# A change to a kernel

A Trainium2 kernel in raw Bass. Each change is traced through the code before it is run; then its result is given, and at the end why.

## The inputs

From the reference program:

~~~python
kernel_name = 'mk_gnn_resnorm_d2_gnn_r8_cd8d7b'
~~~

The reference program's inputs, by name, type and shape:

~~~text
x: float32 [1250, 1024]
src: int32 [40000]
dst: int32 [40000]
edge_type_2: int32 [40000]
L0_gnn_ln_weight: float32 [1024]
L0_gnn_W_rel: float32 [2, 1024, 286]
L0_gnn_W_root: float32 [1024, 286]
L0_gnn_conv_bias: float32 [286]
L0_gnn_wo_weight: float32 [286, 1024]
L1_gnn_ln_in_g: float32 [1024]
L1_gnn_ln_in_b: float32 [1024]
L1_gnn_W1: float32 [1024, 512]
L1_gnn_b1: float32 [512]
L1_gnn_W2: float32 [512, 256]
L1_gnn_b2: float32 [256]
L1_gnn_layer_Wa: float32 [3, 256, 256]
L1_gnn_layer_ba: float32 [3, 256]
L1_gnn_layer_Wb: float32 [3, 256, 256]
L1_gnn_layer_bb: float32 [3, 256]
L1_gnn_layer_ng: float32 [3, 256]
L1_gnn_layer_nb: float32 [3, 256]
L1_gnn_Wd1: float32 [256, 512]
L1_gnn_bd1: float32 [512]
L1_gnn_Wd2: float32 [512, 1024]
L1_gnn_bd2: float32 [1024]
L1_gnn_out_g: float32 [1024]
L1_gnn_out_b: float32 [1024]
~~~

## The kernel

This version passes the check below. Parts that the changes do not touch are left out, as marked.

~~~python
from contextlib import ExitStack
import concourse.bass as bass
from concourse import mybir
ALU = mybir.AluOpType
ACT = mybir.ActivationFunctionType
AX = mybir.AxisListType
F32 = mybir.dt.float32
F32R = mybir.dt.float32r
F16 = mybir.dt.float16
BF16 = mybir.dt.bfloat16
I32 = mybir.dt.int32
N, D, E = 1250, 1024, 40000
P = 125
T = N // P
PM = P // 16 * 16
KD = D // 128
R, F = 2, 286
FW = 3 * F
FH = FW // 2
# ... lines 20 to 25 stand in the diff
LOW = 128
G = E // (P * J)
GP = G + 4
W = 11
NW = -(-N // W)
C = T * W
ND = N + 24
H1, HB, L = 512, 256, 3
K1, K2 = H1 // 128, HB // 128
SPAN = 16
ROUND = 1.5 * 2 ** 18
UG = KD + 1
PIECES = ((0, 1), (1, 2), (2, 4), (4, 6), (6, 8))
C0, CS = 374, 300
CH = [(0, 250), (250, 500), (750, 500)]
LAG = 3
CUT = 416
EPS0, EPS = 1e-6, 1e-5
def graph_kernel(nc, x, src, dst, typ, ln_w, w_rel, w_root, conv_b, wo, g_in, b_in, w1, b1, w2, b2,
                 wa, ba, wb, bb, ng, nb, wd1, bd1, wd2, bd2, g_out, b_out, out):
    with ExitStack() as ctx:
        top = [16512]
        def at(off, name, shape, dt):
            return nc.alloc_sbuf_tensor_at(name, shape, dt, offset=off)
        def size(shape, dt):
            n = 2 if dt in (F16, BF16) else 4
# ... lines 52 to 60 left out
        (adj, ident, eps0, epsc, xt, bign, rs0, zero, rc), base = stack(top[0], [
            ("adj", [P, R, T, ND], F32R), ("ident", [128, 128], F32), ("eps0", [P, 1], F32),
            ("epsc", [P, 1], F32), ("xt", [P, D], F32), ("bign", [1, 2], I32), ("rs0", [P, 1], F32), ("zero", [P, 1], F32), ("rc", [P, 2, 2], F32)])
        y_base = base
        (y_hi, y_lo, y_root), base = stack(base, [
            ("y_hi", [P, T, YH], F32R), ("y_lo", [P, T, 2 * F], F32R), ("y_root", [P, T, F], F32)])
        lo_base = y_base + size([P, T, YH], F32R)
        y_f = at(lo_base, "y_f", [P, T, 2 * F], F32)
        (junk1,), end = stack(lo_base + 8 * 4 * 2 * F, [("junk1", [P, D], F32)])
        assert end <= base - size([P, T, F], F32)
        (src_i, dst_i, typ_i, e_code, e_mark, bounds, lnw8, iota_r), end = stack(base - size([P, T, F], F32), [
            (n, [G, J * P], d) for n, d in (("src_i", I32), ("dst_i", I32), ("typ_i", I32), ("e_code", F32), ("e_mark", F32))] + [
            ("bounds", [G, 2 * H], F32), ("lnw8", [KD, 128], F32), ("iota_r", [128, 128], F32)])
        assert end <= base
        (e_low, e_blk, gaps, ends), end = stack(lo_base + 4 * 4 * 2 * F, [
            ("e_low", [G, J * P], F32), ("e_blk", [G, J * P], F32), ("gaps", [1, 480], F32), ("ends", [1, 2, H * G], F32)])
        assert end <= lo_base + 8 * 4 * 2 * F
        p1 = base
        (w_all, xn, xnT, oh_low, oh_code, iota_c, iota_l, iota_i, edge, farC, codeF, lnw,
         mini, miniF, small1, signs), end1 = stack(p1, [
             ("w_all", [128, KD, FW], F32), ("xn", [P, D], F32), ("xnT", [128, KD, P], F32),
             ("oh_low", [P, 2, H, LOW, JH], BF16), ("oh_code", [P, 2, H, R * C, JH], BF16),
             ("iota_c", [P, R * C, JH], F16), ("iota_l", [P, LOW, JH], F16), ("iota_i", [128, 1], F32),
             ("edge", [P, 2, GP, J], F16), ("farC", [P, GP, J], F32),
             ("codeF", [P, GP, J], F16), ("lnw", [128, KD], F32),
             ("mini", [1, GP * H], I32), ("miniF", [1, GP * H], F32), ("small1", [P, 8], F32), ("signs", [1, 8], F32)])
# ... lines 87 to 93 stand in the diff
        def x_of(v):
            return (xt, xn)[v]
        def x1(t):
            return x1_first[:, t] if t < 6 else x1_rest[:, t - 6] if t < 9 else xt[:]
        adj1 = top[0] + size([P, T, ND], F32)
        adj1_end = top[0] + size([P, R, T, ND], F32)
        (w1_s, w2_s, xh, hT, r1T), end3 = stack(adj1, [
            ("w1_s", [128, KD, H1], F32), ("w2_s", [128, K1, HB], F32), ("xh", [P, 2, D], F32),
            ("hT", [128, KD, 2 * P], F32), ("r1T", [128, K1, 2 * P], F32)])
        (rT, wd1_s, wd2_s, nb_b, wb_s), end = stack(adj1, [
            ("rT", [128, K2, N], F32), ("wd1_s", [128, K2, H1], F32), ("wd2_s", [128, K1, D], F32),
            ("nb_b", [P, L, HB], F32), ("wb_s", [128, K2, HB], F32)])
        z_base = max(end, end3)
        (zT,), end = stack(z_base, [("zT", [128, K2, N], F32)])
        assert end <= adj1_end, (end, adj1_end)
        adj_x = at(top[0], "adj_x", [P, R, T, ND], F32)
        (dT, h3T, x_bo, s5, ot), end5 = stack(top[0], [
            ("dT", [128, K1, 2 * P], F32), ("h3T", [128, K2, 2 * P], F32), ("x_bo", [P, 2, D], F32),
            ("s5", [P, 2, D], F32), ("ot", [P, 2, D], F32)])
        assert end5 <= adj1
        (h, wa_s, h_hi, h_lo, zt, st4, small4, mv4, mv5, sd5, rs5, tl), end4 = stack(y_base, [
            ("h", [P, T, HB], F32), ("wa_s", [128, K2, HB], F32), ("h_hi", [P, T, HB], F32R),
            ("h_lo", [P, T, HB], F32R), ("zt", [P, 5, HB], F32),
            ("st4", [P, 2, 6], F32), ("small4", [P, 8], F32), ("mv4", [P, 2, 2], F32),
            ("mv5", [P, 2, 4], F32), ("sd5", [P, 2, 4], F32), ("rs5", [P, 2, 4], F32), ("tl", [P, 8], F32)])
        assert end4 <= root_base, (end4, root_base)
        (w5, junk), end = stack(y_base + size([P, T, HB], F32) + size([128, K2, HB], F32) + size([128, K1, 2 * P], F32), [
            ("w5", [P, 2, D], F32), ("junk", [P, D], F32)])
# ... lines 122 to 125 left out
        wo_base = root_base + size([P, 9, D], F32)
        (bd2_b, go_b, bo_b, bb_b, ng_b), end5b = stack(wo_base, [
            ("bd2_b", [P, D], F32), ("go_b", [P, D], F32), ("bo_b", [P, D], F32),
            ("bb_b", [P, L, HB], F32), ("ng_b", [P, L, HB], F32)])
        assert end5b <= wo_base + size([P, 3, D], F32) + size([P, F], F32) + size([P, 5, F], F32)
        pb = ctx.enter_context(nc.psum_tensor("banks", [128, 8, 512], F32))
# ... lines 132 to 137 left out
        def spread(a):
            return a.rearrange("(o d) -> o d", o=1).broadcast_to([P, a.shape[0]])
        x_t, out_t = tiled(x), tiled(out)
        lnw_in, consts_in, x_in = sem("lnw_in"), sem("consts_in"), sem("x_in")
# ... lines 142 to 149 left out
        wo_in, w2_in, wab_in, wd_in, rows_in, fin_in = (sem("wo_in"), sem("w2_in"), sem("wab_in"),
# ... lines 151 to 164 left out
        agg_mm, root_b, cnt_max, cnt_rcp, rel0_added, pre_elu, neg_part, elu_parts, elu_done = (
            sem(n) for n in ("agg_mm", "root_b", "cnt_max", "cnt_rcp", "rel0_added", "pre_elu",
                             "neg_part", "elu_parts", "elu_done"))
        adj_sum, adj_self, yT_ps, yT_copied, wo_mm, res_done, res_stats, res_mv = (
            sem(n) for n in ("adj_sum", "adj_self", "yT_ps", "yT_copied", "wo_mm", "res_done",
# ... lines 170 to 201 left out
        def load_w(eng, q):
            ks = slice(*PIECES[q])
            part = slice(ks.start * 128, ks.stop * 128)
            eng.dma_start(w_all[:, ks, 0:F], w_root[part].rearrange("(k p) f -> p k f", p=128)).then_inc(w_in[q], 16)
            for r in range(R):
                eng.dma_start(w_all[:, ks, (r + 1) * F:(r + 2) * F],
                              w_rel[r, part].rearrange("(k p) f -> p k f", p=128)).then_inc(w_in[q], 16)
        def zeros(n):
            return zero[:, 0:1].rearrange("p (a b) -> p a b", a=1).broadcast_to([P, T, n])
        @block.sync
        def _(sp):
            def load_x(t, v):
                for rows in row_parts:
                    sp.dma_start(x_of(v)[rows], x_t[t][rows]).then_inc(xs_in[v], 16)
            load_x(0, 0)
            sp.dma_start(lnw8[:], ln_w.rearrange("(k p) -> k p", p=128)).then_inc(lnw_in, 16)
            for q in range(len(PIECES)):
                load_w(sp, q)
            load_x(1, 1)
            with sp.Fori(0, T // 2 - 1) as i:
                for v in range(2):
                    sp.wait_ge(xnT_ps, i * 4 + 2 * v + 2)
                    sp.wait_ge(xn_sq, i * 2 + v + 1)
                    for rows in row_parts:
                        sp.dma_start(x_of(v)[rows], x_t[bass.ds(i * 2 + v + 2, 1), rows].rearrange("o p d -> (o p) d")).then_inc(xs_in[v], 16)
            sp.wait_ge(xnT_ps, 2 * T - 2)
            sp.wait_ge(xn_sq, T - 1)
            for rows in row_parts:
                sp.dma_start(xt[rows], x_t[0][rows]).then_inc(x_in, 16)
            sp.wait_ge(adj_done, 1)
# ... lines 232 to 240 stand in the diff
                for rows in row_parts:
                    sp.dma_start(xt[rows], x_t[t][rows]).then_inc(x_in, 16)
            for t in range(1, T - 1):
                next_x(t)
                if t <= len(vectors):
                    a, d = vectors[t - 1]
                    with nc.allow_non_contiguous_dma(reason="vectors onto the partitions, 4 bytes each"):
                        sp.dma_start(a[:], column(d)).then_inc(consts_in, 16)
            sp.dma_start(b2_b[:], spread(b2)).then_inc(consts_in, 16)
            sp.wait_ge(agg_mm, T)
            sp.wait_ge(adj_sum, T)
            for f in range(K1):
                cols = slice(f * 128, (f + 1) * 128)
                sp.dma_start(w1_s[:, :, cols], w1[:, cols].rearrange("(k p) f -> p k f", p=128)).then_inc(w1_in[f], 16)
                if f == 1:
                    next_x(T - 1)
            sp.dma_start(w2_s[:], w2.rearrange("(k p) f -> p k f", p=128)).then_inc(w2_in, 16)
            def weights_of(i):
                sp.dma_start(wb_s[:], wb[i].rearrange("(k p) f -> p k f", p=128)).then_inc(wab_in, 16)
                with nc.allow_non_contiguous_dma(reason="a vector onto the partitions, 4 bytes each"):
                    sp.dma_start(ba_c[:], column(ba[i])).then_inc(wab_in, 16)
            def spread_rows(a, d):
                sp.dma_start(a[:], d.rearrange("l d -> (l d)").rearrange("(o d) -> o d", o=1)
# ... lines 264 to 270 stand in the diff
            spread_rows(ng_b, ng)
            sp.wait_ge(h_mm, 1 + T)
            weights_of(0)
            spread_rows(nb_b, nb)
            sp.dma_start(wd1_s[:], wd1.rearrange("(k p) f -> p k f", p=128)).then_inc(wd_in, 16)
            sp.dma_start(wd2_s[:], wd2.rearrange("(k p) f -> p k f", p=128)).then_inc(wd_in, 16)
            for i in range(1, L):
                sp.wait_ge(wb_mm, T * i)
                sp.dma_start(wa_s[:], wa[i].rearrange("(k p) f -> p k f", p=128)).then_inc(wab_in, 16)
                weights_of(i)
            for t in range(T - 1):
                sp.wait_ge(f_done, t + 1)
                for rows in row_parts:
                    sp.dma_start(out_t[t][rows], ot[rows, t % 2]).then_inc(out_done[t % 2], 16)
            sp.wait_ge(f_done, T)
            rows, rest = row_parts
            sp.dma_start(out_t[T - 1][rows, CUT:D], ot[rows, (T - 1) % 2, CUT:D]).then_inc(out_done[(T - 1) % 2], 16)
            sp.wait_ge(half_done, 1)
            sp.dma_start(out_t[T - 1][rest], ot[rest, (T - 1) % 2]).then_inc(out_done[(T - 1) % 2], 16)
            for u in range(2):
                sp.wait_ge(out_done[u], 32 * T // 2)
            sp.wait_ge(out_half, 16)
        @block.gpsimd
        def _(pool):
            pool.iota(iota_r[:], [[1, 128]], base=0, channel_multiplier=0,
# ... lines 296 to 301 left out
            for c0 in (0, YH - 2):
                pool.tensor_scalar(y_hi[:, :, c0:c0 + 2], zero[:, 0:1].rearrange("p (a b) -> p a b", a=1).broadcast_to([P, T, 2]),
                                   1.0, None, ALU.add).then_inc(ones_set, 1)
            for t in range(T):
                pool.wait_ge(y_copied, 1 + t + 1)
                pool.tensor_tensor(y_lo[:, t], y_f[:, t], y_hi[:, t, 2:2 + 2 * F], ALU.subtract).then_inc(y_split, 1)
            def second_norm(t):
# ... lines 309 to 311 left out
                pool.tensor_scalar(xh[:, t % 2], x1(t), small2[:, 2, t:t + 1], small2[:, 3, t:t + 1],
# ... lines 313 to 316 left out
            def with_bd2(t):
                pool.wait_ge(xh_ready, t + 1)
                pool.tensor_tensor(x1(t), x1(t), bd2_b[:], ALU.add).then_inc(xb_done, 1)
# ... lines 320 to 332 left out
            with pool.Fori(1, L) as i:
# ... lines 334 to 338 left out
            for t in range(T):
                if t >= 2:
                    pool.wait_ge(o_res, t - 1)
                pool.tensor_tensor(x_bo[:, t % 2], x1(t), bo_b[:], ALU.add).then_inc(xo_done, 1)
        @block.scalar
        def _(act):
# ... lines 345 to 351 left out
            def root_of(t, v):
                act.wait_ge(xn_sq, t + 1)
                act.activation(small1[:, 2 + v:3 + v], small1[:, v:v + 1], ACT.Sqrt, bias=eps0[:, 0:1],
                               scale=1.0 / D).then_inc(xn_sd, 1)
# ... lines 356 to 361 left out
            def evacuate(t, v):
# ... lines 363 to 367 left out
                act.activation(root, pb[0:P, 2 + 2 * v, 0:F], ACT.Copy, scale=rstd)
                act.activation(hi[:, 2:2 + FA], pb[0:P, 2 + 2 * v, F:FH], ACT.Copy, scale=rstd)
                act.activation(hi[:, 2 + FA:2 + 2 * F], pb[0:P, 3 + 2 * v, 0:FH], ACT.Copy, scale=rstd)
                whole = y_f[:, bass.ds(t, 1)].rearrange("p o f -> p (o f)")
                act.activation(whole[:, 0:FA], pb[0:P, 2 + 2 * v, F:FH], ACT.Copy, scale=rstd)
                act.activation(whole[:, FA:2 * F], pb[0:P, 3 + 2 * v, 0:FH], ACT.Copy, scale=rstd).then_inc(y_copied, 1)
            def tile_of_1(t, v, uses, last, cleared=None):
# ... lines 375 to 377 left out
                if not last:
# ... lines 379 to 394 left out
            act.copy(lnw[:], pb[:, 4, 480:480 + KD]).then_inc(lnw_set, 1)
            act.wait_ge(lnw_set, 1)
            act.wait_ge(xnT_ps, 1)
            weigh(0)
            act.wait_ge(xnT_ps, 2)
            weigh(1)
            squares(0, 0)
            root_of(0, 0)
            act.wait_ge(small_set, 3)
            filled(0, slice(0, C0), C0).then_inc(adj_zero, 1)
            act.wait_ge(codes_ready, 1)
            act.copy(farC[:, 0:G], pb[0:P, 1, 0:J * G].rearrange("p (j g) -> p g j", j=J)).then_inc(far_copied, 1)
            act.wait_ge(xnT_ps, 3)
            act.wait_ge(proj_mm, 1 + 1)
            weigh(0)
            squares(1, 1)
            root_of(1, 1)
            evacuate(0, 0)
            with act.Fori(0, T // 2 - 2) as i:
                tile_of_1(i * 2 + 1, 1, i * 32 + 64, False, i * CS + C0)
                tile_of_1(i * 2 + 2, 0, i * 32 + 64, False, i * CS + C0)
            for t in (T - 3, T - 2):
                tile_of_1(t, t % 2, 32 * ((t + 1) // 2) + 32, False)
            tile_of_1(T - 1, 1, None, True)
            def elu_parts_of(t):
# ... lines 420 to 430 stand in the diff
            def first_norm(t):
                act.wait_ge(ln1_shift, t + 1)
                act.activation(x1(t), x1(t), ACT.Identity, scale=small2[:, 0, t:t + 1],
                               bias=small2[:, 1, t:t + 1]).then_inc(x1_ready, 1)
            def second_sd(t):
                act.wait_ge(x1_mv, t + 1)
                act.activation(small2[:, 2, t:t + 1], mv[:, t, 3:4], ACT.Sqrt, bias=epsc[:, 0:1]).then_inc(ln2_sd, 1)
            def weigh_first(c):
                act.wait_ge(r1_mm, 1 + c * K1)
                act.wait_ge(xhT_ps, c * 4 + 1)
                for i in range(4):
                    ins = act.activation(hT[:, i, 0:P], pb[:, 0, i * P:(i + 1) * P], ACT.Identity,
                                         scale=g_c[:, i:i + 1], bias=b_c[:, i:i + 1])
                ins.then_inc(hT_lo, 1)
            def relus_of_3(c, blocks):
                for f in blocks:
                    if f == 0:
                        act.wait_ge(h_mm, 1 + c * 2)
                    act.wait_ge(r1_mm, 1 + c * K1 + f + 1)
                    act.activation(r1T[:, f], pb[:, 4 + f % 2, 0:2 * P],
                                   ACT.Relu, bias=b1_c[:, f:f + 1]).then_inc(r1_done, 1)
            elu_parts_of(0)
            for t in range(1, T):
                turned(t - 1)
                if t > 1:
                    first_norm(t - 2)
                elu_parts_of(t)
                if t < T - 1:
                    if t > 1:
# ... lines 460 to 466 stand in the diff
            second_sd(T - 3)
            first_norm(T - 2)
            relus_of_3(0, [0])
            first_sd(T - 1)
            second_sd(T - 2)
            first_norm(T - 1)
            relus_of_3(0, [1])
            second_sd(T - 1)
            relus_of_3(0, range(2, K1))
            def high_part(t, made):
                act.wait_ge(h_done, 1 + made)
                act.copy(h_hi[:, t], h[:, t]).then_inc(hi_done, 1)
            for c in range(1, T // 2):
                weigh_first(c)
                for t in (2 * c - 2, 2 * c - 1):
                    high_part(t, t + 1)
                relus_of_3(c, range(K1))
            for t in (T - 2, T - 1):
                high_part(t, t + 1)
            def z_copies(i):
                for c, (c0, n) in enumerate(CH):
                    act.wait_ge(z_mm, i * 3 + c + 1)
                    act.copy(zT[:, 0, c0:c0 + n], pb[:, c, 0:n]).then_inc(z_lo, 1)
            def relus_of_a(i, c):
                c0, n = CH[c]
                for f in range(K2 if c == 2 else 1):
                    act.wait_ge(wa_mm, i * 6 + 2 * c + f + 1)
                    act.activation(rT[:, f, c0:c0 + n], pb[:, 3 * f + c, 0:n], ACT.Relu,
                                   bias=ba_c[:, f:f + 1]).then_inc(r_lo, 1)
            def z_deviation(i, t):
                act.wait_ge(z_mv, i * T + t + 1)
                act.activation(small4[:, 2 + t % 2:3 + t % 2], mv4[:, t % 2, 1:2], ACT.Sqrt,
                               bias=epsc[:, 0:1]).then_inc(z_sd, 1)
            with act.Fori(0, L - 1) as i:
# ... lines 501 to 511 left out
            def copies(c):
                act.wait_ge(h3T_ps, c + 1)
                act.wait_ge(d1_mm, 1 + c * K1)
                act.copy(h3T[:].rearrange("p k (u n) -> p u k n", u=2),
                         pb[:, 0 if c < 2 else 6, 0:4 * P].rearrange("p (u k n) -> p u k n", u=2, k=K2)).then_inc(h3T_done, 1)
            def relus(c, blocks):
                for f in blocks:
# ... lines 519 to 523 left out
            def deviation(t, m, mean, squares, done):
# ... lines 525 to 529 left out
                act.activation(sd5[:, u, m:m + 1], sd5[:, u, m + 1:m + 2], ACT.Sqrt, bias=epsc[:, 0:1],
                               scale=1.0 / D).then_inc(done, 1)
# ... lines 532 to 549 left out
            copies(0)
# ... lines 551 to 554 left out
            copies(1)
# ... lines 556 to 561 left out
            copies(2)
# ... lines 563 to 566 left out
            for c in range(1, T // 2):
# ... lines 568 to 575 left out
                if c + 2 < T // 2:
                    copies(c + 2)
# ... lines 578 to 584 left out
            act.activation(junk[:, 512:D], s5[:, u, 512:D], ACT.Square, bias=tl[:, 3:4], accum_out=tl[:, 5:6]).then_inc(f_sq, 1)
            act.wait_ge(f_sq, T)
            act.wait_ge(half_bias, 2)
            act.activation(sd5[:, u, 2:3], tl[:, 5:6], ACT.Sqrt, bias=tl[:, 6:7], scale=1.0 / D).then_inc(f_sd, 1)
# ... lines 589 to 593 left out
            rows = row_parts[0]
            act.dma_start(out_t[t][rows, 0:CUT], ot[rows, u, 0:CUT]).then_inc(out_half, 16)
        @block.tensor
        def _(pe):
            for s in (proj_mm, wo_mm, r1_mm, h_mm, d1_mm, d2_mm,):
                pe.sem_inc(s, 1)
            def turn_edges(f, a):
                for j in range(J):
                    ins = pe.transpose(pb[0:P, f, j * G:(j + 1) * G], a[:, j * P:(j + 1) * P], ident[0:G, 0:G])
# ... lines 603 to 609 left out
            def turn(q, v):
                for i in range(4):
                    k = 4 * q + i
                    ins = pe.transpose(pb[:, 6 + q, i * P:(i + 1) * P], x_of(v)[:, k * 128:(k + 1) * 128], ident[0:P, 0:P])
# ... lines 614 to 620 left out
            def tile_of_1(t, v, g0, odd, rows, uses):
# ... lines 622 to 625 left out
                extra = rows - KD
# ... lines 627 to 649 left out
            pe.transpose(pb[:, 4, 480:480 + KD], lnw8[:], ident[0:KD, 0:KD]).then_inc(lnw_ps, 1)
# ... lines 651 to 654 left out
            for u in range(KD):
                if u == 0:
                    pe.wait_ge(xnT_copied, 1 + 1)
                if u == 4:
                    pe.wait_ge(xnT_copied, 1 + 2)
                for q, ks in enumerate(PIECES):
                    if u == ks[0]:
                        pe.wait_ge(w_in[q], 48)
                if u == 2:
                    pe.wait_ge(bounds_ready, 1)
                    for i in range(2 * H):
                        ins = pe.transpose(pb[0:1, 4 + i // H, i % H * G:(i % H + 1) * G], bounds[:, i:i + 1], ident[0:G, 0:G])
                    ins.then_inc(bounds_ps, 1)
                if u == 4:
                    pe.wait_ge(lows_ready, 1)
                    turn_edges(0, e_low)
                if u == 5:
                    pe.wait_ge(edges_ready, 1)
                    turn_edges(1, e_code).then_inc(edges_ps, 1)
                if u == KD - 1:
                    pe.wait_ge(xs_in[1], 32)
                    turn(0, 1)
                products(u, 0)
            pe.wait_ge(codes_ready, 1)
            pe.wait_ge(far_copied, 1)
            with pe.Fori(0, T // 2 - 1) as i:
                tile_of_1(i * 2 + 1, 1, i * (2 * UG), 0, UG, i * 32 + 64)
                tile_of_1(i * 2 + 2, 0, i * (2 * UG) + UG, UG % 2, UG, i * 32 + 64)
# ... lines 683 to 708 stand in the diff
                            k = 4 * q + i
                            ins = pe.transpose(pb[:, 2 * u + q, i * P:(i + 1) * P],
                                               xh[:, u, k * 128:(k + 1) * 128], ident[0:P, 0:P])
                        ins.then_inc(xhT_ps, 1)
            def chunk_of_3(c, last):
                pe.wait_ge(hT_lo, 1 + c + 1)
                pe.wait_ge(hT_hi, 1 + c + 1)
                pe.wait_ge(r1_done, 1 + c * K1)
                for f in range(K1):
                    if f == 1:
                        pe.wait_ge(res_done, T)
                    if f >= 2:
                        pe.wait_ge(r1_done, 1 + c * K1 + f - 1)
                    pe.wait_ge(w1_in[f], 16)
                    for k in range(KD):
                        ins = pe.matmul(pb[:, 4 + f % 2, 0:2 * P], w1_s[:, k, f * 128:(f + 1) * 128], hT[:, k],
                                        start=(k == 0), stop=(k == KD - 1))
                    ins.then_inc(r1_mm, 1)
                if not last:
                    turn_chunk(c + 1)
                pe.wait_ge(r1_done, 1 + c * K1 + K1)
                pe.wait_ge(w2_in, 16)
                pe.wait_ge(h_done, 1 + c * 2)
                for u in range(2):
                    for k in range(K1):
                        ins = pe.matmul(pb[0:P, 6 + u, 0:HB], r1T[:, k, u * P:(u + 1) * P], w2_s[:, k],
                                        start=(k == 0), stop=(k == K1 - 1))
                    ins.then_inc(h_mm, 1)
            def relations(kind, a):
                for t in range(T):
                    if t >= 2:
                        pe.wait_ge(pre_elu, t - 1)
                    b = 2 * (t % 2)
                    for s in range(T):
                        if t > 0 and s == (T - 2 if t == 1 else T // 2):
                            turn_elu(t - 1)
                        if s == T - 1 and t == 0:
                            pe.wait_ge(y_split, 2 + T)
                        for r in range(R):
                            w0 = 2 * (1 - r)
                            mine = a[:, r, s, t * P:(t + 1) * P]
                            pe.matmul(pb[0:P, b + r, 0:F + 2], mine, y_hi[:, s, r * (F + 2):(r + 1) * (F + 2)].bitcast(kind),
                                      start=(s == 0), stop=False)
                            ins = pe.matmul(pb[0:P, b + r, w0:w0 + F], mine, y_lo[:, s, r * F:(r + 1) * F].bitcast(kind),
# ... lines 753 to 759 stand in the diff
            pe.wait_ge(y_split, 1 + T)
            with pe.If(big > 0):
                with pe.Fori(0, NW * G) as i:
                    pe.wait_ge(s_onehots, i + 1)
                    count(0).then_inc(s_counts_mm, 1)
                pe.wait_ge(adj_done, 1)
                relations(F32, adj_x)
            with pe.Else():
# ... lines 768 to 775 stand in the diff
            chunk_of_3(T // 2 - 1, True)
            def passes(s):
                if s < T - 1:
                    return [(False, c, f, part) for f in range(K2) for part in (h_hi, h_lo)
                            for c in range(len(CH))]
                return [(True, c, f, part) for c in range(len(CH)) for f in range(K2)
                        for part in (h_hi, h_lo)]
            def aggregate(s):
                with pe.If(big > 0):
                    for c, (c0, n) in enumerate(CH):
                        for f in range(K2):
                            ins = pe.matmul(pb[:, 3 * f + c, 0:n], h[:, s, f * 128:(f + 1) * 128],
                                            adj_x[:, 0, s, c0:c0 + n], start=(s == 0), stop=(s == T - 1))
                        if s == T - 1:
                            ins.then_inc(z_mm, 1)
                with pe.Else():
                    for s_last, c, f, part in passes(s):
                        c0, n = CH[c]
                        ins = pe.matmul(pb[:, 3 * f + c, 0:n], part[:, s, f * 128:(f + 1) * 128],
                                        adj[:, 0, s, c0:c0 + n], start=(s == 0 and part is h_hi),
                                        stop=(s_last and part is h_lo))
                        if s_last and f == K2 - 1 and part is h_lo:
                            ins.then_inc(z_mm, 1)
            def first(i, c):
                c0, n = CH[c]
                pe.wait_ge(z_lo, i * 3 + c + 1)
                pe.wait_ge(z_hi, i * 3 + c + 1)
# ... lines 803 to 836 left out
            with pe.Fori(0, L - 1) as i:
                layer(i)
            def turn_h(c):
# ... lines 840 to 850 left out
                for u in range(2):
                    for k in range(K2):
                        ins = pe.transpose(pb[:, 0 if c < 2 else 6, (2 * u + k) * P:(2 * u + k + 1) * P],
                                           h[:, 2 * c + u, k * 128:(k + 1) * 128], ident[0:P, 0:P])
# ... lines 855 to 907 left out
            for c in range(1, T // 2):
                last = c + 1 == T // 2
                decode_2(c, 0, 0)
                if not last:
# ... lines 912 to 914 left out
                if not last:
# ... lines 916 to 922 left out
        def _(dve):
# ... lines 924 to 930 left out
            dve.tensor_scalar(ident[:], iota_r[:], iota_i[:, 0:1], None, ALU.is_equal).then_inc(small_set, 1)
            dve.tensor_copy(iota_l[:], iota_r[0:P].rearrange("p (n o) -> p n o", o=1).broadcast_to([P, LOW, JH]))
# ... lines 933 to 988 left out
            def spread_out(a, g, n):
                return a[:, bass.ds(g, 1)].rearrange("p o (q j) -> p (o q) j", q=H).rearrange(
                    "p q (o j) -> p q o j", o=1).broadcast_to([P, H, n, JH])
            def both(a, n):
                return a[:].rearrange("p (o n) j -> p o n j", o=1).broadcast_to([P, H, n, JH])
# ... lines 994 to 1011 left out
            def tile_of_1(t, v, g0, odd, rows, placed):
                base = bases(g0)
                for u in range(rows):
# ... lines 1015 to 1022 left out
                    more = rows == UG or u + 2 < rows
# ... lines 1024 to 1029 left out
                    if u + 1 < rows:
                        base = bases(g + 1)
            def counted(placed):
                with dve.Fori(0, T // 2 - 1) as i:
# ... lines 1034 to 1037 left out
            def far_counted():
                dve.wait_ge(counts_free, G + 2)
                dve.wait_ge(onehots, G)
                dve.wait_ge(far_copied, 1)
                dve.tensor_scalar(farC[:], farC[:], float(W), None, ALU.add).then_inc(far_ready, 1)
                dve.tensor_scalar(miniF[:], mini[:], -float(W), None, ALU.add).then_inc(far_ready, 1)
                dve.wait_ge(far_ready, 2)
                with dve.Fori(1, NW + 1) as w:
                    dve.tensor_scalar(farC[:], farC[:], -float(W), None, ALU.add).then_inc(s_codes, 1)
                    dve.tensor_scalar(miniF[:], miniF[:], float(W), float(N), ALU.add, ALU.min).then_inc(s_codes, 1)
                    dve.wait_ge(s_codes, w * 4 - 2)
                    dve.tensor_copy(codeF[:], farC[:]).then_inc(s_codes, 1)
                    dve.tensor_copy(mini[:], miniF[:]).then_inc(s_codes, 1)
                    with dve.Fori(0, G) as g:
                        dve.wait_ge(s_codes, w * 4)
                        lows(g, 0)
                        codes(g, 0, codeF).then_inc(s_onehots, 1)
                        dve.wait_ge(s_counts_mm, w * G - G + g + 1)
                        base = bases(g)
                        for q in range(H):
                            cols = adj_x[:, :, :, bass.ds(base[q], W)]
                            dve.tensor_tensor(cols, cols, window(0, q), ALU.add).then_inc(s_added, 1)
                            dve.wait_ge(s_added, (w * G - G + g) * H + q + 1)
            def after_counts():
                dve.memset(small1[:, 7:8], 0.0).then_inc(adj_done, 1)
                dve.wait_ge(cb_in, 16)
                dve.wait_ge(y_copied, 1 + T)
# ... lines 1065 to 1072 stand in the diff
                counts = pb[0:P, 2 * b:2 * b + 2].rearrange("p r c -> p (r c)")[:, 0:512 + F + 1:512 + F]
                dve.tensor_scalar(rc[:, 0], counts, 1.0, None, ALU.max).then_inc(cnt_max, 1)
                dve.wait_ge(cnt_max, t + 1)
                dve.reciprocal(rc[:, 1], rc[:, 0]).then_inc(cnt_rcp, 1)
                dve.wait_ge(cnt_rcp, t + 1)
                dve.wait_ge(root_b, t + 1)
                dve.scalar_tensor_tensor(sums, pb[0:P, 2 * b, 2:F + 2], rc[:, 1, 0:1], sums, ALU.mult, ALU.add).then_inc(rel0_added, 1)
                dve.wait_ge(rel0_added, t + 1)
                dve.scalar_tensor_tensor(sums, pb[0:P, 2 * b + 1, 0:F], rc[:, 1, 1:2], sums, ALU.mult, ALU.add).then_inc(pre_elu, 1)
                dve.wait_ge(pre_elu, t + 1)
                dve.tensor_scalar(below, sums, 0.0, None, ALU.min).then_inc(neg_part, 1)
                cols = slice(t * P, (t + 1) * P)
                dve.tensor_tensor(adj[:, 0, :, cols], adj[:, 0, :, cols], adj[:, 1, :, cols], ALU.add).then_inc(adj_sum, 1)
                dve.wait_ge(elu_parts, t + 1)
# ... lines 1087 to 1100 stand in the diff
                dve.bn_stats(st2[:, 1], x1(t)[:, 512:D]).then_inc(res_stats, 1)
                dve.wait_ge(res_stats, t + 1)
                dve.bn_aggr(mv[:, t, 0:2], st2[:].rearrange("p a b -> p (a b)")).then_inc(res_mv, 1)
                dve.wait_ge(res_mv, t + 1)
            def shift(t, m, r, sd, rstd, done):
                dve.wait_ge(sd, t + 1)
                dve.reciprocal(small2[:, r, t:t + 1], small2[:, r, t:t + 1]).then_inc(rstd, 1)
                dve.wait_ge(rstd, t + 1)
                dve.scalar_tensor_tensor(small2[:, r + 1, t:t + 1], mv[:, t, m:m + 1], -1.0, small2[:, r, t:t + 1],
                                         ALU.mult, ALU.mult).then_inc(done, 1)
            def first_shift(t):
                shift(t, 0, 0, ln1_sd, ln1_rstd, ln1_shift)
            def second_stats(t):
                dve.wait_ge(x1_ready, t + 1)
                dve.bn_stats(st2[:, 0], x1(t)[:, 0:512])
                dve.bn_stats(st2[:, 1], x1(t)[:, 512:D]).then_inc(x1_stats, 1)
                dve.wait_ge(x1_stats, t + 1)
                dve.bn_aggr(mv[:, t, 2:4], st2[:].rearrange("p a b -> p (a b)")).then_inc(x1_mv, 1)
                dve.wait_ge(x1_mv, t + 1)
            def second_shift(t):
                shift(t, 2, 2, ln2_sd, ln2_rstd, ln2_shift)
            def weigh_turned(c):
                dve.wait_ge(r1_mm, 1 + c * K1)
                for u, q in ((0, 1), (1, 0), (1, 1)):
                    dve.wait_ge(xhT_ps, c * 4 + 2 * u + q + 1)
                    for i in range(4):
                        k = 4 * q + i
                        ins = dve.tensor_scalar(hT[:, k, u * P:(u + 1) * P], pb[:, 2 * u + q, i * P:(i + 1) * P],
# ... lines 1129 to 1135 left out
            def aggregated(adj):
                for t in range(T):
                    relations(t, t % 2, adj)
                    last = t == T - 1
                    if t > 1 and not last:
# ... lines 1141 to 1143 left out
                    if t > 1 and not last:
                        second_shift(t - 2)
                    if t > 0 and not last:
# ... lines 1147 to 1179 left out
            with dve.Fori(1, T // 2 - 1) as c:
# ... lines 1181 to 1185 left out
            def layer(i, last):
# ... lines 1187 to 1217 left out
                for t in range(T):
                    if t + 1 < T and not (last and t == 1):
                        stats(t + 1)
                    update(t)
                    if last and t == 1:
                        stats(t + 1)
            with dve.Fori(0, L - 1) as i:
                layer(i, False)
            layer(L - 1, True)
            def decoded(t):
# ... lines 1228 to 1232 left out
                dve.scalar_tensor_tensor(s5[:, u], pb[0:P, 2 + 2 * u:4 + 2 * u].rearrange("p a b -> p (a b)"), 1.0,
                                         x1(t), ALU.mult, ALU.add, accum_out=mv5[:, u, 0:1]).then_inc(o_sum, 1)
                dve.wait_ge(o_sum, t + 1)
                dve.tensor_scalar(mv5[:, u, 1:2], mv5[:, u, 0:1], -1.0 / D, None, ALU.mult).then_inc(o_mv, 1)
# ... lines 1237 to 1242 left out
            def weighed(t):
# ... lines 1244 to 1254 left out
                dve.tensor_scalar(mv5[:, u, 3:4], mv5[:, u, 2:3], -1.0 / D, None, ALU.mult).then_inc(f_mv, 1)
            def half_sum(t, q, total):
                u = t % 2
                part = slice(q * 512, (q + 1) * 512)
                return dve.scalar_tensor_tensor(s5[:, u, part], pb[0:P, 2 + 2 * u + q], 1.0, x1(t)[:, part], ALU.mult, ALU.add,
# ... lines 1260 to 1280 left out
            dve.tensor_scalar(mv5[:, u, 1:2], mv5[:, u, 0:1], tl[:, 0:1], -1.0 / D, ALU.add, ALU.mult).then_inc(o_mv, 1)
# ... lines 1282 to 1293 left out
            dve.tensor_scalar(mv5[:, u, 3:4], tl[:, 1:2], tl[:, 2:3], -1.0 / D, ALU.add, ALU.mult).then_inc(f_mv, 1)
# ... lines 1295 to 1301 left out
            dve.scalar_tensor_tensor(tl[:, 6:7], tl[:, 4:5], 1.0 / D, tl[:, 6:7], ALU.mult, ALU.subtract).then_inc(half_bias, 1)
# ... lines 1303 to 1305 left out
            dve.tensor_scalar(ot[:, u, CUT:D], s5[:, u, CUT:D], rs5[:, u, 1:2], rs5[:, u, 2:3], ALU.mult,
# ... lines 1307 to 1312 left out
def kernel(**inputs):
# ... lines 1314 to 1323 left out
    out = nc.dram_tensor("out_x", (N, D), F32, kind="ExternalOutput").ap()
# ... lines 1325 to 1327 left out
~~~

## The check

Each version is built for the chip and then run in the instruction-level simulator with its race detector on. The run must end, and the outputs must be finite and agree with the reference within bounds. A version can fail by a data race, a semaphore race, a deadlock, NaN or inf, wrong values, a read of memory that it has not written, or a refusal by the build. The simulator fills memory that was never written with NaN and refuses most reads of bytes that still belong to an earlier tile.

## Change 1, to the kernel above

~~~diff
--- before.py
+++ after.py
@@ -20,6 +20,7 @@
 FA = F // 2
 YH = 2 * F + 4
 FB = [128, 128, F - 256]
+Q, QW = 4, D // 4
 J = 4
 H = 2
 JH = J // H
@@ -87,7 +88,7 @@
         root_base = p1 - size([P, T, F], F32)
         (x1_rest, x1_first, wo_s, cb_b, ybuf, yT, tails, mv, small2, st2, b2_b, g_c, b_c, b1_c, ba_c, bd1_c), end2 = stack(root_base, [
             ("x1_rest", [P, 3, D], F32), ("x1_first", [P, 6, D], F32), ("wo_s", [128, 3, D], F32), ("cb_b", [P, F], F32),
-            ("ybuf", [P, 5, F], F32), ("yT", [128, 3, P], F32), ("tails", [P, 64], F32), ("mv", [P, T, 4], F32),
+            ("ybuf", [P, 5, F], F32), ("yT", [128, 3, P], F32), ("tails", [P, 32 * Q], F32), ("mv", [P, T, 4], F32),
             ("small2", [P, 4, T + 2], F32), ("st2", [P, 2, 6], F32),
             ("b2_b", [P, HB], F32), ("g_c", [128, KD], F32), ("b_c", [128, KD], F32),
             ("b1_c", [128, K1], F32), ("ba_c", [128, K2], F32), ("bd1_c", [128, K1], F32)])
@@ -232,9 +233,9 @@
             sp.wait_ge(proj_mm, 1 + 2 * T)
             sp.dma_start(cb_b[:], spread(conv_b)).then_inc(cb_in, 16)
             sp.dma_start(wo_s[:, 0:2, :], wo[0:256].rearrange("(k p) d -> p k d", p=128)).then_inc(wo_in, 16)
-            for q in range(2):
-                sp.dma_start(wo_s[32 * q:32 * q + FB[2], 2, q * 512:(q + 1) * 512],
-                             wo[256:F, q * 512:(q + 1) * 512]).then_inc(wo_in, 16)
+            for q in range(Q):
+                sp.dma_start(wo_s[32 * q:32 * q + FB[2], 2, q * QW:(q + 1) * QW],
+                             wo[256:F, q * QW:(q + 1) * QW]).then_inc(wo_in, 16)
             vectors = ((g_c, g_in), (b_c, b_in), (b1_c, b1), (bd1_c, bd1))
             def next_x(t):
                 sp.wait_ge(res_done, t)
@@ -264,7 +265,7 @@
                              .broadcast_to([P, L * HB]).rearrange("p (l d) -> p l d", l=L)).then_inc(rows_in, 16)
             sp.wait_ge(rel0_added, T)
             sp.dma_start(wa_s[:], wa[0].rearrange("(k p) f -> p k f", p=128)).then_inc(wab_in, 16)
-            sp.wait_ge(wo_mm, 1 + 2 * T)
+            sp.wait_ge(wo_mm, 1 + Q * T)
             for a, d in ((bd2_b, bd2), (go_b, g_out), (bo_b, b_out)):
                 sp.dma_start(a[:], spread(d)).then_inc(fin_in, 16)
             spread_rows(bb_b, bb)
@@ -420,11 +421,11 @@
                 act.wait_ge(neg_part, t + 1)
                 act.activation(ybuf[:, 2], ybuf[:, 1], ACT.Exp)
                 act.activation(ybuf[:, 3], ybuf[:, 0], ACT.Relu).then_inc(elu_parts, 1)
-            def turned(t):
+            def turned(t, b=4):
                 act.wait_ge(yT_ps, t + 1)
-                act.wait_ge(wo_mm, 1 + 2 * t)
-                act.copy(yT[:, 0:2].rearrange("p k n -> p (k n)"), pb[:, 4, 0:2 * P])
-                act.copy(yT[0:64, 2], pb[0:64, 4, 2 * P:3 * P]).then_inc(yT_copied, 1)
+                act.wait_ge(wo_mm, 1 + Q * t)
+                act.copy(yT[:, 0:2].rearrange("p k n -> p (k n)"), pb[:, b, 0:2 * P])
+                act.copy(yT[:, 2], pb[:, b + 1, 0:P]).then_inc(yT_copied, 1)
             def first_sd(t):
                 act.wait_ge(res_mv, t + 1)
                 act.activation(small2[:, 0, t:t + 1], mv[:, t, 1:2], ACT.Sqrt, bias=epsc[:, 0:1]).then_inc(ln1_sd, 1)
@@ -460,7 +461,7 @@
                         second_sd(t - 2)
                     first_sd(t - 1)
             act.wait_ge(adj_sum, T)
-            turned(T - 1)
+            turned(T - 1, 2)
             act.wait_ge(consts_in, 16 * 5)
             weigh_first(0)
             first_sd(T - 2)
@@ -683,26 +684,30 @@
             pe.wait_ge(big_ready, 1)
             big = pe.value_load(bign[0:1, 0:1], min_val=0, max_val=1)
             tile_of_1(T - 1, 1, (T - 2) * UG, 0, G - (T - 2) * UG, None)
-            def turn_elu(t):
+            def turn_elu(t, b=4):
                 pe.wait_ge(elu_done, t + 1)
+                if t > 0 and b == 4:
+                    pe.wait_ge(res_done, t)
                 for i in range(2):
-                    pe.transpose(pb[:, 4, i * P:(i + 1) * P], ybuf[:, 4, i * 128:(i + 1) * 128], ident[0:P, 0:P])
-                pe.transpose(pb[0:64, 4, 2 * P:3 * P], tails[:], ident[0:P, 0:P]).then_inc(yT_ps, 1)
+                    pe.transpose(pb[:, b, i * P:(i + 1) * P], ybuf[:, 4, i * 128:(i + 1) * 128], ident[0:P, 0:P])
+                pe.transpose(pb[:, b + 1, 0:P], tails[:], ident[0:P, 0:P]).then_inc(yT_ps, 1)
             def project(t):
                 pe.wait_ge(yT_copied, t + 1)
                 if t > 0:
                     pe.wait_ge(res_done, t)
-                for q in range(2):
+                for q in range(Q):
                     for i in range(2):
-                        pe.matmul(pb[0:P, 5 + q], yT[:, i], wo_s[:, i, q * 512:(q + 1) * 512],
+                        pe.matmul(pb[0:P, 4 + q, 512 - QW:512], yT[:, i], wo_s[:, i, q * QW:(q + 1) * QW],
                                   start=(i == 0), stop=False)
-                for q in range(2):
+                for q in range(Q):
                     rows = slice(32 * q, 32 * q + FB[2])
-                    ins = pe.matmul(pb[0:P, 5 + q], yT[rows, 2], wo_s[rows, 2, q * 512:(q + 1) * 512],
+                    ins = pe.matmul(pb[0:P, 4 + q, 512 - QW:512], yT[rows, 2], wo_s[rows, 2, q * QW:(q + 1) * QW],
                                     start=False, stop=True)
                     ins.then_inc(wo_mm, 1)
-            def turn_chunk(c):
+            def turn_chunk(c, shared=False):
                 for u in range(2):
+                    if shared and u == 1:
+                        pe.wait_ge(yT_copied, T)
                     pe.wait_ge(xh_ready, c * 2 + u + 1)
                     for q in range(2):
                         for i in range(4):
@@ -753,7 +758,7 @@
                                             start=False, stop=(s == T - 1))
                     ins.then_inc(agg_mm, 1)
                     if t == 1:
-                        pe.wait_ge(wo_in, 48)
+                        pe.wait_ge(wo_in, 16 + 16 * Q)
                     if t > 0:
                         project(t - 1)
             pe.wait_ge(ones_set, 2)
@@ -768,8 +773,8 @@
                 pe.wait_ge(adj_done, 1)
                 relations(F32R, adj)
             pe.wait_ge(pre_elu, T)
-            turn_elu(T - 1)
-            turn_chunk(0)
+            turn_elu(T - 1, 2)
+            turn_chunk(0, True)
             project(T - 1)
             with pe.Fori(0, T // 2 - 1) as c:
                 chunk_of_3(c, False)
@@ -1065,8 +1070,8 @@
                 dve.memset(tails[:], 0.0).then_inc(tails_set, 1)
                 dve.wait_ge(tails_set, 1)
             sums, below, exps, above, elu = (ybuf[:, i] for i in range(5))
-            def twice(a):
-                return a[:, 256:F].rearrange("p (o n) -> p o n", o=1).broadcast_to([P, 2, FB[2]])
+            def copies(a):
+                return a[:, 256:F].rearrange("p (o n) -> p o n", o=1).broadcast_to([P, Q, FB[2]])
             def relations(t, b, adj):
                 dve.tensor_tensor(sums, y_root[:, t], cb_b[:], ALU.add).then_inc(root_b, 1)
                 dve.wait_ge(agg_mm, t + 1)
@@ -1087,14 +1092,14 @@
                 if t > 0:
                     dve.wait_ge(yT_ps, t)
                 dve.scalar_tensor_tensor(elu[:, 0:256], exps[:, 0:256], -1.0, above[:, 0:256], ALU.add, ALU.add)
-                dve.scalar_tensor_tensor(tails[:].rearrange("p (q n) -> p q n", q=2)[:, :, 0:FB[2]], twice(exps), -1.0,
-                                         twice(above), ALU.add, ALU.add).then_inc(elu_done, 1)
+                dve.scalar_tensor_tensor(tails[:].rearrange("p (q n) -> p q n", q=Q)[:, :, 0:FB[2]], copies(exps), -1.0,
+                                         copies(above), ALU.add, ALU.add).then_inc(elu_done, 1)
                 dve.wait_ge(adj_sum, t + 1)
                 dve.tensor_tensor(adj[:, 0, t, cols], adj[:, 0, t, cols], ident[0:P, 0:P], ALU.add).then_inc(adj_self, 1)
             def residual(t):
-                dve.wait_ge(wo_mm, 1 + 2 * (t + 1))
+                dve.wait_ge(wo_mm, 1 + Q * (t + 1))
                 dve.wait_ge(x_in, 32 * (t + 1))
-                dve.scalar_tensor_tensor(x1(t), xt[:], 2.0, pb[0:P, 5:7].rearrange("p a b -> p (a b)"),
+                dve.scalar_tensor_tensor(x1(t).rearrange("p (q n) -> p q n", q=Q), xt[:].rearrange("p (q n) -> p q n", q=Q), 2.0, pb[0:P, 4:8, 512 - QW:512],
                                          ALU.mult, ALU.add).then_inc(res_done, 1)
                 dve.wait_ge(res_done, t + 1)
                 dve.bn_stats(st2[:, 0], x1(t)[:, 0:512])
~~~

### Trace

1. Hunks in order.
- `Q, QW = 4, D // 4`: Q = 4, QW = 256.
- `tails` grows from [P,64] to [P,128], 256 bytes more per partition.
- sync: `wo_s` tail rows load in four pieces at partitions 0, 32, 64, 96, each incrementing `wo_in`. A later sync wait becomes `1 + Q * T`.
- scalar `turned(t, b=4)`: reads bank b (columns 0:250) and bank b+1 (0:125). The last call takes b = 2.
- tensor `turn_elu(t, b=4)`: writes banks b and b+1, with a new `res_done` wait. `project` writes banks 4..7, columns 256:512. `turn_chunk` gains `shared`. The `wo_in` wait is recomputed.
- vector: `twice` becomes `copies`, four copies into `tails`; `residual` reads `pb[0:P, 4:8, 512 - QW:512]`.

2. Do the counts agree? `wo_in` receives 16 for rows 0..255 and 4 × 16 for the tails, 80 in all; the wait is `16 + 16 * Q` = 80. `wo_mm` starts at 1 and each `project` adds 4. `residual(t)` waits 1 + 4(t+1), `turned(t)` waits 1 + 4t, and sync waits 41 after ten tiles. All match. The printed uses are consistent.

3. Are shapes and written bytes sound? FB[2] = 286 − 256 = 30. `tails` is cleared by `dve.memset(tails[:], 0.0)`, then columns 32q..32q+29 are filled for q = 0..3. The transpose takes [125,128] to [128,125], and ACT copies all 128 partitions into `yT[:, 2]`. The tail matmul for q = 3 uses rows 96..125 of both operands. Those `wo_s` rows and columns 768:1024 were loaded by the q = 3 DMA. No unwritten byte is read.

The residual views are [125,4,256] on `x1(t)`, `xt` and PSUM, with only one tensor input in PSUM. That is legal for the vector engine. The region end checks for `end2` are not printed, and the growth is small.

4. Do the four accumulations disturb each other? Each q has its own bank. The `start=(i == 0)` matmul clears the bits of that bank, then i = 1 and the tail add. The tail matmuls use different row tiles but different banks, so the row-tile restriction in the Trainium skill's PSUM page is met. Columns 256:512 fit in the bank. The transposed columns 0:250 have been copied before `project` by `pe.wait_ge(yT_copied, t + 1)`.

5. Steady loop: can transposes of tile t meet the residual read of tile t−1? Take t = 5. PE is inside `relations` for tile 6, at s = 5, and calls `turn_elu(5)`. It waits `elu_done >= 6` and `res_done >= 5`, so residual(4) has finished reading banks 4..7. `project(4)` was issued at the end of tile 5, so its `wo_mm` increments do not depend on this wait.

For t = 0 there is no residual to wait for. For t = 8 (in tile 9) the wait is for residual(7), whose `project` ended tile 8. No cycle appears in the printed lines; the vector call order around it is partly left out. The added wait matters: columns 0:250 and 256:512 are different bytes but the same bank.

6. Last tile. `relations(9)` used b = 2, banks 2 and 3. `pe.wait_ge(pre_elu, T)` says the vector engine finished with them, so `turn_elu(9, 2)` may write there. `turned(9, 2)` reads them, waiting `yT_ps >= 10` and `wo_mm >= 37`, which `project(8)` supplies. `turn_chunk(0, True)` writes banks 0 and 1 for u = 0, then waits `yT_copied >= 10` before banks 2 and 3. ACT reaches `turned(T - 1, 2)` before `weigh_first(0)`, so this wait can be met. `project(9)` then waits `res_done >= 9`, which protects residual(8). This tail closes.

7. What follows `project(9)` on PE? `chunk_of_3(0, False)`. Its f = 0 pass writes `pb[:, 4 + f % 2, 0:2 * P]`, which is bank 4, partitions 0..127. Formerly bank 4 held only transposes and the residual read 5:7. Now residual(9) reads bank 4, columns 256:512, over partitions 0..124. What orders the f = 0 matmuls after that read?

The waits before f = 0 are `hT_lo >= 2`, `hT_hi >= 2`, `r1_done >= 1` and `w1_in[0] >= 16`. The residual wait stands one block later: `if f == 1: pe.wait_ge(res_done, T)`. That covered bank 5 and the later banks 6 and 7, but not bank 4.

8. Does one of those earlier waits imply residual(9)? `hT_lo` comes from `weigh_first(0)`, which needs `r1_mm`, `xhT_ps` and `consts_in`; none depends on residual(9). `w1_in[0]` follows `agg_mm` and `adj_sum` only. `r1_done >= 1` has no dependence on it here.

`hT_hi` belongs to the vector side of the weighing. `weigh_turned(0)` needs `r1_mm >= 1` and `xhT_ps` up to 4, all available before `project(9)`. Whether the vector queue puts it before or after residual(9) lies in left-out lines 1147 to 1179. If it came after, `dve.wait_ge(res_done, t + 1)` inside `residual` would order it.

The printed lines lean the other way. ACT issues `relus_of_3(0, [0])` ahead of `first_sd(T - 1)`, so block f = 0 is meant to run while residual(9) is pending. Sync loads tile 9 into `xt` only after the second piece of `w1`. A `res_done >= T` wait at f = 1 is needed only if `hT_hi` does not already imply it.

9. Consequence: after `project(9)` increments `wo_mm` to 41, the vector engine may read banks 4..7 while PE starts f = 0 into bank 4. The Trainium skill's PSUM page says a TensorE write and a VectorE read in one bank and quadrant collide even at disjoint columns. No byte is overwritten, but the bank conflict is unordered. The start flag clears bits and not data, so values alone would survive.

10. Remaining places. Block f = 1 onward waits `res_done >= 10`, so banks 5, 6 and 7 are safe. Later chunks come after it. Bank 7's earlier xn transposes were consumed before the products that feed `y_split`. The first transposes into banks 4 and 5 come after `y_split >= 1 + T`, so the evacuations are complete.

11. Weighing: counts, shapes, accumulation and the last-tile sharing close. The open fault is the first matmul block of `chunk_of_3(0)` into bank 4 against residual(9), with its guard still at f = 1. The one uncertainty is the unseen vector order. The forecast is an unordered PSUM bank access.

Verdict before the run: it fails with a data race (chance of passing: 25 in 100).

### Result

The version failed with a data race.

~~~text
PsumBankConflict: PSUM bank conflict (core 0): DVE READ(banks) and the earlier PE WRITE(banks) both use PSUM bank 4, partitions 0-31, and nothing orders them: the earlier instruction is PE instruction #1149 and engine DVE is only synchronized with PE instructions through #1148.
Prior Instruction I-2954 :  PE Matmult wait:S[w1_in0]>=16 out=[dt.float32@banks_set+2048:[[4096, 128], [1, 250]]] in=[dt.float32@hT_110_set:[[2000, 128], [1, 250]], dt.float32@w1_s_107_set:[[4096, 128], [1, 128]]] start_tensor_calc=True stop_tensor_calc=False tile_size=(128, 128) tile_position=(0, 0) 
Current Instruction I-5346 : DVE TensorScalarPtr wait:S[x_in]>=320 out=[dt.float32@xt_53_set:[[1024, 125], [1, 1024]]] in=[dt.float32@xt_53_set:[[1024, 125], [1, 1024]], 2, dt.float32@banks_set+2304:[[4096, 125], [512, 4], [1, 256]]] op0=AluOpType.mult reverse0=False op1=AluOpType.add reverse1=False apply_transpose=False is_tensor_scalar_addr=False is_scalar_tensor_tensor=True is_tensor_tensor_scan=False negate_second_output=False  update:S[res_done]++1
~~~

## Trying a fix

Steps 7 to 9 found this fault. PE instruction #1149, writing bank 4 from `hT` and `w1_s`, is block `f == 0` of `chunk_of_3(0)`. The DVE read with `x_in` at 320 is `residual(9)`. The `res_done` wait must precede that first block.

~~~diff
--- before.py
+++ after.py
@@ -721,5 +721,5 @@
                 pe.wait_ge(r1_done, 1 + c * K1)
                 for f in range(K1):
-                    if f == 1:
+                    if f == 0:
                         pe.wait_ge(res_done, T)
                     if f >= 2:
~~~

`res_done >= 10` now precedes every matmul of the chunk, so `residual(9)` has left banks 4 to 7. It needs `project(9)` and tile 9's load, and neither waits for block 0. A deadlock would need a left-out vector wait on block 0 ahead of `residual(9)`, or on an ACT step behind `relus_of_3(0, [0])`; that is unlikely. No count or size changes. A bank fault hidden later remains the smaller risk. Chance of passing: 90 in 100.

The patched version passed the check.

The run confirms that waiting for `residual(9)` before block f = 0 removes the bank 4 conflict and that no deadlock follows; the patched version was not run on a chip. The forecast's doubt rested on left-out vector lines, and the passing run settles it. The patch cures the fault and keeps the change whole. It gives up the overlap of block f = 0 with `residual(9)`; no other printed place needs mending.

## Why change 1 failed

The Trainium skill's PSUM page gives the rule: a TensorE write and a VectorE read in one bank and quadrant at the same time collide even at disjoint columns, giving an error and mostly wrong data in the read. Before the change the residual read banks 5 and 6 only, so block f = 0 in bank 4 needed no guard, and the wait at f = 1 came in time for bank 5. A chip run that overlaps the two would be harmed (not run).

The trace in hindsight. The trace found the real cause. Steps 7 to 9 decided it: bank 4, the guard at f = 1, disjoint bytes in one bank. The message settles the doubt of step 8, since nothing orders the matmul and `residual(9)`. That step rested partly on left-out vector lines and on inference from the ACT order.

Step 9's "values alone would survive" does not hold for a chip: the skill's PSUM page says that colliding reads mostly get wrong data.

Step 8 is too strong in "only" for `w1_in[0]`: the sync queue has also waited for `res_done` up to 8 in `next_x`, though that does not reach `residual(9)`. Step 10 cites `y_split >= 1 + T`, which need not cover the last tile, since `relations` waits for `2 + T` at s = T - 1 of its first tile; that later wait also precedes the first `turn_elu`, so the step's conclusion is not harmed.

Recounted: `wo_in` 16 + 64 = 80, final `wo_mm` 1 + 40 = 41, `turned(9)` waits for 37; all hold.

To carry over. When a change makes a write or a read use another PSUM bank, list every access to that bank by another engine, before it and after it, and check that a wait orders each pair that shares a quadrant, even where the columns are disjoint. A wait that stands after the first such access comes too late.
